# A change to a kernel

A Trainium2 kernel in raw Bass. Each change is traced through the code before it is run; then its result is given, and at the end why.

## The inputs

The reference program's inputs, by name, type and shape:

~~~text
x: float32 [8, 256, 128]
ctx_1024: float32 [8, 1601, 128]
L0_xattn_Wq: float32 [128, 1024]
L0_xattn_Wk: float32 [128, 1024]
L0_xattn_Wv: float32 [128, 1024]
L0_xattn_Wo: float32 [1024, 128]
L0_ffn_gate_weight: float32 [8, 128]
L0_ffn_W1: float32 [8, 128, 512]
L0_ffn_b1: float32 [8, 512]
L0_ffn_W2: float32 [8, 512, 128]
L0_ffn_b2: float32 [8, 128]
L0_ffn_Ws1: float32 [128, 512]
L0_ffn_bs1: float32 [512]
L0_ffn_Ws2: float32 [512, 128]
L0_ffn_bs2: float32 [128]
L1_xattn_Wq: float32 [128, 128]
L1_xattn_bq: float32 [128]
L1_xattn_Wk: float32 [128, 128]
L1_xattn_bk: float32 [128]
L1_xattn_Wv: float32 [128, 128]
L1_xattn_bv: float32 [128]
L1_xattn_Wr: float32 [128, 128]
L1_xattn_br: float32 [128]
L1_ffn_base_W: float32 [128, 128]
L1_ffn_base_b: float32 [128]
L1_ffn_shared_A: float32 [16, 128]
L1_ffn_shared_B: float32 [128, 16]
L1_ffn_routed_A: float32 [6, 16, 128]
L1_ffn_routed_B: float32 [6, 128, 16]
L1_ffn_router_W: float32 [6, 128]
L1_ffn_router_b: float32 [6]
~~~

## The kernel

This version passes the check below. Parts that the changes do not touch are left out, as marked.

~~~python
import concourse.bass as bass
from concourse import mybir
from contextlib import ExitStack
import math
F32 = mybir.dt.float32
F32R = mybir.dt.float32r
BF16 = mybir.dt.bfloat16
U32 = mybir.dt.uint32
ACT = mybir.ActivationFunctionType
ALU = mybir.AluOpType
AX = mybir.AxisListType
P = 128
B, S, D = 8, 256, 128
N = 1601
H, HD = 16, 64
NC = -(-N // P)
LAST = N - (NC - 1) * P
TILES = B * S // P
# ... lines 19 to 22 left out
def f32(ap):
    return ap.bitcast(F32)
# ... lines 25 to 59 left out
class MoeTensors:
    def __init__(self, nc, es, E, F):
        def sb(name, shape, dt=F32):
            return es.enter_context(nc.sbuf_tensor("m_" + name, shape, dt))
        FC = F // P
        self.ROWS = FC * (E + 1) + (E + 1) + E
        self.K = [sb("K_hi", [P, 2, NC * P], F32R), sb("K_lo", [P, 2, NC * P], F32R)]
        self.xT = [k[:, :, :].rearrange("p a n -> p (a n)")[:, 0:B * S] for k in self.K]
        self.W1 = [sb("W1_hi0", [P, F], F32R), sb("W1_lo0", [P, F], F32R)]
        self.W2 = [sb("W2_hi0", [P, F], F32R), sb("W2_lo0", [P, F], F32R)]
        self.smallT = sb("smallT", [P, self.ROWS])
# ... lines 71 to 76 stand in the diff
            return es.enter_context(nc.sbuf_tensor("f_" + name, shape, dt))
        ER = E * RK
# ... lines 79 to 82 left out
        self.xT = sb("xT", [P, B * S])
# ... lines 84 to 91 left out
def attention_0(nc, x, ctx_in, wq, wk, wv, wo, moe_small, ws1, ws2, M, XS, ident):
    GROUPS = 4
    PAIRS = H // 2 // GROUPS
    STEPS = NC
    STAGES = GROUPS * B
    PIECES = [(0, 402), (402, 400), (802, 400), (1202, 400)]
    K_PIECES = PIECES[:3] + [(1202, NC * P - 1202)]
# ... lines 99 to 117 left out
        return 0 if kind in ("pv", "recip", "shift", "scan", "xn", "stat", "aggr", "rstd", "scale") else 1
# ... lines 119 to 127 left out
        first, middle, last = [[[] for _ in range(STEPS)] for _ in range(3)]
# ... lines 129 to 198 left out
        return sum(uses(kind) for slot in slots for _, kind, _ in slot)
# ... lines 200 to 205 left out
    def numbered(slots, use):
        out = []
        for slot in slots:
            row = []
            for s, kind, i in slot:
                row.append((s, kind, i, use if uses(kind) else None))
                use += uses(kind)
            out.append(row)
        return out
# ... lines 215 to 218 left out
    with ExitStack() as es:
        def sb(name, shape, dt=F32):
            return es.enter_context(nc.sbuf_tensor("a_" + name, shape, dt))
        def sem(name):
            return es.enter_context(nc.semaphore("a_" + name))
        c_nat = sb("c_nat", [P, NC, D])
        cT = [[sb(f"cT_{part}{i}", [P, NC * P], F32R) for part in ("hi", "lo")] for i in range(2)]
# ... lines 226 to 231 left out
        Wq = [sb("Wq_hi", [P, H * HD], F32R), sb("Wq_lo", [P, H * HD], F32R)]
# ... lines 233 to 266 left out
        Sc = es.enter_context(nc.psum_tensor("a_scores", [P, 2, PAIRS * S], F32))
        PV = es.enter_context(nc.psum_tensor("a_pv", [P, 2, PAIRS * S], F32))
        X = es.enter_context(nc.psum_tensor("a_work", [P, BANKS, 512], F32))
        x_loaded, rest_loaded, c_loaded = sem("x_loaded"), sem("rest_loaded"), sem("c_loaded")
# ... lines 271 to 279 left out
        consts, pick_ready = sem("consts"), sem("pick_ready")
# ... lines 281 to 354 left out
            def body(it, c):
                b = c // GROUPS + 1
                if c % GROUPS == 0 and (it is not None or 0 < b < B) and c > 0:
                    taken(sp, it, items_of(plan(proj_plan(c - 1)), c - 1, ("proj",))[0])
                    load_residual(at(it, 2, b), b % 2)
                if c % GROUPS == 2 and (it is not None or b + 1 < B):
                    taken(sp, it, items_of(plan(c), b, ("cxT",))[0])
                    sp.nop(nofuse=True)
                    sp.wait_ge(col_done, at(it, 4, 2 * b + 2))
                    load_context(at(it, 2, b + 1))
# ... lines 365 to 377 left out
            def link(ins):
                chain[0] += 1
                ins.then_inc(pool_chain, 1)
                pool.wait_ge(pool_chain, chain[0])
# ... lines 382 to 441 left out
        def _(pe):
            def split_product(out, a, b, cols_a, cols_b):
                nc.tensor.matmul(out, a[0][:, cols_a], b[0][:, cols_b], start=True, stop=False)
                nc.tensor.matmul(out, a[0][:, cols_a], b[1][:, cols_b], start=False, stop=False)
                return nc.tensor.matmul(out, a[1][:, cols_a], b[0][:, cols_b], start=False, stop=True)
# ... lines 447 to 464 left out
            def item(it, s, kind, i, use):
# ... lines 466 to 521 left out
                elif kind == "ml":
                    all_taken(pe, None, items_of(plan(STAGES - 1), STAGES, ("mT",))[0:i + 1])
                    taken(pe, None, items_of(plan(STAGES - 1), STAGES, ("mw",))[0])
                    E = M.gwT[0].shape[1]
# ... lines 526 to 565 left out
            def body(it, c):
                for j, slot in enumerate(plan(c)):
                    if j + 1 < STEPS:
                        scores(it, c, j + 1)
                    elif has_next(it, c):
                        scores(it, c + 1, 0)
                    for s, kind, i, use in slot:
                        if kind == "pv":
                            pv(it, *previous(c, j))
                            pv(it, c, j)
                        elif use is not None:
                            item(it, s, kind, i, use)
# ... lines 578 to 648 left out
            def exp(it, c, j):
                act.wait_ge(scores_done, steps_of(it, c, j + 1))
                if j == 0 and c % GROUPS == 0:
                    act.wait_ge(col_done, at(it, 4, 2 * (c // GROUPS) + 2))
                if c > 0 or j >= 4:
                    act.wait_ge(pv_done, steps_of(it, c, j - 3))
                    added = c * (STEPS - 1) + max(j - 4, 1) if j >= 4 else (c - 1) * (STEPS - 1) + j + STEPS - 4
                    act.wait_ge(den_added, at(it, (STEPS - 1) * TURN, added))
                nc.scalar.activation(probs[:, buffer(c, j), :].rearrange("p (o n) -> p o n", o=2), Sc[:, :, :], ACT.Exp,
                                     bias=mask_col[:, c // GROUPS % 2, j:j + 1]).then_inc(probs_done, 1)
# ... lines 659 to 686 left out
        def _(dve):
            chain = [0]
            def link(ins):
                chain[0] += 1
                ins.then_inc(dve_chain, 1)
                dve.wait_ge(dve_chain, chain[0])
# ... lines 693 to 720 left out
            def item(it, s, kind, i, use):
# ... lines 722 to 820 left out
                elif kind == "ml":
                    n = len(m_tiles(i))
                    E = M.gwT[0].shape[1]
# ... lines 824 to 826 left out
            def body(it, c):
                for j, slot in enumerate(plan(c)):
                    if c == 0 and j == STD_STEP + 2:
                        dve.wait_ge(rest_std, 1)
                        nc.vector.reciprocal(stats[:, 1, REST], stats[:, 1, REST]).then_inc(rest_std, 1)
                    if c == 0 and j == STEPS - 1:
                        dve.wait_ge(xn_all, 1)
                    for s, kind, i, use in slot:
                        item(it, s, kind, i, use)
            for s, kind, i, use in prologue_items():
                item(None, s, kind, i, use)
            stages(dve, body)
# ... lines 839 to 845 stand in the diff
    FC = F // P
# ... lines 847 to 851 left out
    LATE = slice(TILES - 2, TILES)
    NORMED, LOGITS = 3, 5
    ROUND_AT = [10 + 3 * r for r in range(ROUNDS)]
# ... lines 855 to 860 stand in the diff
        def sem(name):
            return es.enter_context(nc.semaphore("m_" + name))
# ... lines 863 to 865 left out
        xT, smallT, gwT, logits, bit_steps = M.xT, M.smallT, M.gwT, M.logits, M.bit_steps
# ... lines 867 to 882 left out
        before = sb("before", [P, P], BF16)
# ... lines 884 to 896 left out
        Y = es.enter_context(nc.psum_tensor("m_y", [P, 2, 512], F32))
        R = es.enter_context(nc.psum_tensor("m_route", [P, 2, 512], F32))
        found = R[:, 1, 300:301].bitcast(U32)
        threshold = sb("threshold", [P, 1])
        w_loaded = [sem("w_loaded0"), sem("w_loaded1")]
        consts = sem("consts")
        dve_chain = sem("dve_chain")
        var_ready, std_ready, xn_ready = sem("var_ready"), sem("std_ready"), sem("xn_ready")
        xT_filled, xT_hi_done, xT_done = sem("xT_filled"), sem("xT_hi_done"), sem("xT_done")
# ... lines 906 to 911 left out
        w_split = sem("w_split")
# ... lines 913 to 926 stand in the diff
            if it is not None or c * STEPS + k >= 4:
# ... lines 928 to 932 left out
        def _(sp):
            def load_weights(c, up, down):
                sp.dma_start(w1_raw[:, c % 2, :], up).then_inc(w_loaded[c % 2], 16)
                sp.dma_start(w2_raw[:, c % 2, :].rearrange("p (k d) -> p k d", d=D),
                             down.rearrange("(k p) d -> p k d", p=P)).then_inc(w_loaded[c % 2], 16)
# ... lines 938 to 947 left out
            def body(it, c):
                e = at(it, 2, c)
                if it is not None or c > 1:
                    sp.wait_ge(w_split, at(it, 8, 4 * c - 4))
                    load_weights(c + 1, w1[e, :, :], w2[e, :, :])
                if it is not None or c > 1:
                    sp.wait_ge(y_taken, at(it, 2 * TG, c * TG))
                if it is None and c == 2:
                    sp.wait_ge(raw_scaled, TG)
# ... lines 957 to 971 stand in the diff
                raw, W = ((w1_raw, W1), (w2_raw, W2))[n]
                if n == 0:
                    pool.wait_ge(w_loaded[c % 2], at(it, 32, 32 * ((c + 1) // 2)))
# ... lines 975 to 979 left out
                nc.gpsimd.tensor_tensor(W[c % 2][1][:, :], raw[:, c % 2, :], f32(W[c % 2][0][:, :]),
                                        ALU.subtract).then_inc(w_split, 1)
            def body(it, c):
# ... lines 983 to 988 left out
                if it is None and c == 2:
                    for tg in range(TG):
# ... lines 991 to 1002 stand in the diff
        @block.tensor
        def _(pe):
            def late_transposes():
# ... lines 1006 to 1008 left out
                last.then_inc(xT_filled, 1)
            def late_logits():
                pe.wait_ge(xT_done, 1)
                for t in range(2):
                    out, cols = R[:, 0, t * E:(t + 1) * E], slice((TILES - 2 + t) * P, (TILES - 1 + t) * P)
# ... lines 1014 to 1028 left out
            def down(it, c, k):
# ... lines 1030 to 1033 left out
                out, W, cols = Y[:, tg % 2, :], W2[c % 2], slice(fc * P, (fc + 1) * P)
# ... lines 1035 to 1038 left out
            def body(it, c):
                for k in range(STEPS):
                    up(it, c, k)
                    if it is None and c < 2:
                        routing(2 * (c * STEPS + k))
                    if k >= LAG:
                        down(it, c, k - LAG)
                    elif c > 0:
# ... lines 1047 to 1052 stand in the diff
                if g == LOGITS:
                    late_logits()
                if g in ROUND_AT:
                    pe.wait_ge(counted, 3 * (ROUND_AT.index(g) + 1))
                    nc.tensor.matmul(R[:, 1, 0:3], ones_b[:, :], above[:, :], start=True, stop=True)\
                      .then_inc(summed, 1)
                if g == TIES:
                    pe.wait_ge(ties_ready, 2)
                    nc.tensor.matmul(R[:, 0, 0:1], ones_b[:, :], n_greater[:, :], start=True, stop=True)
                    nc.tensor.matmul(R[:, 0, P:2 * P], ones_b[:, :], equal[:, :], start=True, stop=True)
                    nc.tensor.matmul(R[:, 0, 2 * P:3 * P], before[:, :], equal[:, :], start=True,
                                     stop=True).then_inc(ties_summed, 1)
# ... lines 1065 to 1071 stand in the diff
            pe.wait_ge(added, E * TG)
# ... lines 1073 to 1078 left out
        def _(act):
            act.wait_ge(var_ready, 1)
            nc.scalar.activation(stats[:, :, 1], stats[:, :, 1], ACT.Sqrt).then_inc(std_ready, 1)
            act.wait_ge(xT_filled, 1)
            nc.scalar.activation(xT[0][:, (TILES - 2) * P:T], R[:, 1, 0:2 * P], ACT.Copy).then_inc(xT_hi_done, 1)
# ... lines 1084 to 1100 left out
        def _(dve):
            chain = [0]
            def link(ins):
                chain[0] += 1
                ins.then_inc(dve_chain, 1)
                dve.wait_ge(dve_chain, chain[0])
# ... lines 1107 to 1113 left out
            for t in range(2):
                nc.vector.tensor_scalar(xn[:, t, :], XS[:, TILES - 2 + t, :], stats[:, t, 0:1], stats[:, t, 1:2],
                                        ALU.subtract, ALU.mult).then_inc(xn_ready, 1)
            dve.wait_ge(xT_hi_done, 1)
# ... lines 1118 to 1123 left out
            nc.vector.tensor_tensor(logits[:, :, :], logits[:, :, :], bc(top[:, 0, :], E), ALU.subtract).then_inc(centred, 1)
            dve.wait_ge(exped, 1)
            link(nc.vector.tensor_reduce(top[:, 1, :], logits[:, :, :], AX.X, ALU.add))
            link(nc.vector.reciprocal(top[:, 1, :], top[:, 1, :]))
# ... lines 1128 to 1134 stand in the diff
                for j in range(3):
                    nc.vector.tensor_scalar(junk[:, j, :], flat, f32(candidates[:, j:j + 1]), None, ALU.is_ge, ALU.add,
# ... lines 1137 to 1195 left out
            def body(it, c):
                for k in range(STEPS):
# ... lines 1198 to 1200 left out
                    if it is None and c == 2 and k in RAW_AT:
                        tg = RAW_AT.index(k)
# ... lines 1203 to 1205 left out
                        nc.vector.tensor_tensor(raw_y[:, tg, :], raw_y[:, tg, :], gate_rows[:, 1, tg * 512:(tg + 1) * 512],
                                                ALU.mult).then_inc(raw_scaled, 1)
# ... lines 1208 to 1211 left out
                    if k % FC == FC - 1:
                        if k >= FC:
                            take_y(it, c, k // FC - 1)
                        elif c > 0:
# ... lines 1216 to 1221 stand in the diff
                dve.wait_ge(accT_filled, g + 1)
# ... lines 1223 to 1236 stand in the diff
        return 2 * (c > 0) + 8 * (c + 1 < STAGES) + 8 * (c + 2 < STAGES) + EARLY // 4 * (c + 1 == STAGES)
    def numbered(items, use):
        out = []
        for c, kind, i in items:
            takes = kind in ("cT", "angle", "max", "den", "proj", "fT")
# ... lines 1242 to 1253 stand in the diff
        slots = [[] for _ in range(SLOTS)]
# ... lines 1255 to 1274 left out
        use, out = first_use(c), []
        for slot in slots:
            row = [(kind, i, use) for _, kind, i, use in numbered([(c, kind, i) for kind, i in slot], use)]
# ... lines 1278 to 1280 left out
    with ExitStack() as es:
        def sb(name, shape, dt=F32):
            return es.enter_context(nc.sbuf_tensor("b_" + name, shape, dt))
        def sem(name):
            return es.enter_context(nc.semaphore("b_" + name))
        xn = sb("xn", [P, TILES, D])
        parts = sb("parts", [P, TILES, 6])
# ... lines 1288 to 1306 stand in the diff
        maxes = sb("maxes", [P, 2, 8])
# ... lines 1308 to 1314 left out
        ones_b = sb("ones_b", [P, P], BF16)
# ... lines 1316 to 1334 stand in the diff
        den_added, norm_done = sem("den_added"), sem("norm_done")
# ... lines 1336 to 1339 left out
        def filled(eng, it, use):
            eng.wait_ge(bank_full[use % 2], at(it, TURN // 2, use // 2 + 1))
        def taken(eng, it, use):
            eng.wait_ge(bank_free[use % 2], at(it, TURN // 2, use // 2 + 1))
# ... lines 1344 to 1360 left out
        def rows_of(j, k):
            return LAST if 2 * j + k == NC - 1 else P
        def chunks_of(j):
# ... lines 1364 to 1375 stand in the diff
                sp.dma_start(dst[0:LAST, NC - 1, :], ctx_in[b, (NC - 1) * P:N, :]).then_inc(loaded, 16)
# ... lines 1377 to 1385 stand in the diff
                if angles:
                    load_for_transposes(it, c + 2)
                if c > 0 and maxima:
                    sp.wait_ge(pv_done, step_of(it, c, 0))
                    load(c_nat[:, (c + 1) % 2, :, :], at(it, 2, c + 1), c_loaded[(c + 1) % 2])
            stages(sp, body)
            for dst, src in ffn_loads:
# ... lines 1393 to 1399 stand in the diff
                s, (off, w) = prep_of(c, "k_hi"), PIECES[i]
                pool.wait_ge(k_hi_done, at(it, 8, 4 * s + i + 1))
                nc.gpsimd.tensor_tensor(K[s % 2][1][:, off:off + w], cosT[:, i, :w],
                                        f32(K[s % 2][0][:, off:off + w]), ALU.subtract).then_inc(k_lo_done, 1)
            def body(it, c):
                slots = the_plan(it, c)
                for j in range(STEPS):
                    if 0 < j < STEPS - 1:
                        add_probs(it, c, j)
                    for kind, i, use in slots[2 * j] + slots[2 * j + 1]:
                        if kind == "k_hi":
                            k_low(it, c, i)
            def add_probs(it, c, j):
# ... lines 1413 to 1420 left out
                nc.gpsimd.tensor_tensor(den[:, :], first, probs[:, j % 4, :], ALU.add).then_inc(den_added, 1)
            for c, kind, i, use in PROLOGUE:
                if kind == "k_hi":
                    k_low(None, c, i)
# ... lines 1425 to 1454 stand in the diff
                    taken(pe, it, use - 2)
                out = X[:, bank, :]
                if kind == "cT":
                    pe.wait_ge(c_in_loaded, at(it, 64, 32 * (s + 1)))
# ... lines 1459 to 1461 left out
                elif kind == "angle":
                    off, w = PIECES[i]
                    last = split_product(out[:, :w], Wkr, cT, slice(0, D), slice(off, off + w))
                elif kind == "max":
                    off, w = PIECES[i % 4]
# ... lines 1467 to 1520 left out
            def body(it, c):
                tail, maxima, angles = flags(it, c)
                slots = the_plan(it, c)
                for j in range(STEPS):
                    for k in range(2):
# ... lines 1526 to 1529 left out
                            qk(it, c + 1, j + 2 - STEPS, k)
# ... lines 1531 to 1557 stand in the diff
                    filled(act, it, use)
                    w = min(4, NC - 4 * i) * P
                    nc.scalar.activation(cT[0][:, i * 512:i * 512 + w], X[:, use % 2, :w], ACT.Copy)\
                      .then_inc(c_hi_done, 1)
                elif kind == "cos":
                    w = PIECES[i][1]
                    act.wait_ge(angle_steps, at(it, 24, 12 * s + 3 * i + 3))
# ... lines 1565 to 1580 left out
            def exp(it, c, j):
# ... lines 1582 to 1590 left out
                rows, cols = rows_of(j, 0) if chunks_of(j) == 1 else P, chunks_of(j) * S
                nc.scalar.activation(probs[0:rows, j % 4, 0:cols], Sc[0:rows, j % 4, 0:cols], ACT.Exp)\
                  .then_inc(probs_done, 1)
            def body(it, c):
                tail, maxima, angles = flags(it, c)
                slots = the_plan(it, c)
                for j in range(STEPS):
                    if j + 1 < STEPS:
                        exp(it, c, j + 1)
                    elif maxima:
                        exp(it, c + 1, 0)
# ... lines 1602 to 1610 stand in the diff
            chain = [0]
            def link(ins):
                chain[0] += 1
# ... lines 1614 to 1636 stand in the diff
                dve.wait_ge(qs_ready, at(it, 4, 2 * s + 1))
                nc.vector.tensor_tensor(Qs[s % 2][1][:, :], rows, f32(Qs[s % 2][0][:, :]), ALU.subtract)\
                  .then_inc(qs_ready, 1)
            def item(it, c, kind, i, use):
# ... lines 1641 to 1644 left out
                elif kind == "cT":
                    w = min(4, NC - 4 * i) * P
                    cols = slice(i * 512, i * 512 + w)
# ... lines 1648 to 1710 left out
                elif kind == "fscale":
                    for t in range(4 * i, 4 * i + 4):
                        nc.vector.tensor_scalar(FT.xn[:, t, :], XS[:, t, :], FT.stats[:, t, 0:1], FT.stats[:, t, 1:2],
                                                ALU.subtract, ALU.mult).then_inc(f_scaled, 1)
# ... lines 1715 to 1717 left out
            def body(it, c):
# ... lines 1719 to 1726 stand in the diff
def ffn_1(nc, E, RK, FT, XS, ident, out):
    ER = E * RK
    T = B * S
    ROWS = ER + E
    with ExitStack() as es:
        def sb(name, shape, dt=F32):
            return es.enter_context(nc.sbuf_tensor("f_" + name, shape, dt))
        def sem(name):
            return es.enter_context(nc.semaphore("f_" + name))
        xn, parts, stats, xT = FT.xn, FT.parts, FT.stats, FT.xT
# ... lines 1737 to 1752 left out
        consts, dve_chain = sem("consts"), sem("dve_chain")
        var_ready, std_ready, xn_ready = sem("var_ready"), sem("std_ready"), sem("xn_ready")
        small_filled, small_done, wb_filled, wb_done = sem("small_filled"), sem("small_done"), sem("wb_filled"), sem("wb_done")
        xT_filled, xT_done = sem("xT_filled"), sem("xT_done")
# ... lines 1757 to 1856 left out
            def link(ins):
                chain[0] += 1
                ins.then_inc(dve_chain, 1)
                dve.wait_ge(dve_chain, chain[0])
# ... lines 1861 to 1909 left out
def two_layers(nc, x, ctx_1024, L0_xattn_Wq, L0_xattn_Wk, L0_xattn_Wv, L0_xattn_Wo, L0_ffn_gate_weight, L0_ffn_W1,
# ... lines 1911 to 1914 left out
    with ExitStack() as es:
        XS = es.enter_context(nc.sbuf_tensor("tokens", [P, TILES, D], F32))
        ident = es.enter_context(nc.sbuf_tensor("ident", [P, P], F32))
        E, F = L0_ffn_W1.shape[0], L0_ffn_W1.shape[2]
        FC = F // P
        B2, GW = FC * (E + 1), FC * (E + 1) + E + 1
        M = MoeTensors(nc, es, E, F)
        moe_small = [(slice(0, FC), L0_ffn_bs1.rearrange("(k p) -> k p", p=P)),
                     (slice(FC, B2), L0_ffn_b1.rearrange("e (k p) -> (e k) p", p=P)),
                     (slice(B2, B2 + 1), L0_ffn_bs2.rearrange("(a d) -> a d", a=1)),
# ... lines 1925 to 1931 stand in the diff
        ffn_loads = [(FT.small[ER:FT.ROWS, :], L1_ffn_router_W),
                     (FT.small[0:ER, :], L1_ffn_routed_A.rearrange("e r d -> (e r) d")),
                     (FT.base[:, :], L1_ffn_base_W), (FT.sa[:, :], L1_ffn_shared_A), (FT.sbn[:, :], L1_ffn_shared_B),
# ... lines 1935 to 1942 stand in the diff
        'L1_xattn_bq', 'L1_xattn_Wk', 'L1_xattn_bk', 'L1_xattn_Wv', 'L1_xattn_bv', 'L1_xattn_Wr', 'L1_xattn_br',
# ... lines 1944 to 1946 left out
def kernel(**inputs):
# ... lines 1948 to 1953 left out
    for name in _INS:
        a = _np.ascontiguousarray(inputs[name])
        arrays[f"in_{name}_dram"] = a
        args.append(nc.dram_tensor(f"in_{name}_dram", a.shape, _mybir.dt.from_np(a.dtype), kind="ExternalInput").ap())
    for i, (shape, dtype) in enumerate(_OUTS):
        dt = _mybir.dt.from_np(_np.dtype(dtype))
        args.append(nc.dram_tensor(f"out_{i}_dram", shape, dt, kind="ExternalOutput").ap())
# ... lines 1961 to 1963 left out
~~~

## The check

Each version is built for the chip and then run in the instruction-level simulator with its race detector on. The run must end, and the outputs must be finite and agree with the reference within bounds. A version can fail by a data race, a semaphore race, a deadlock, NaN or inf, wrong values, a read of memory that it has not written, or a refusal by the build. The simulator fills memory that was never written with NaN and refuses most reads of bytes that still belong to an earlier tile. The race detector takes semaphore waits and drains, with what follows from them, as order. Queue order serves between TensorE's matmuls and transposes, except in the row-tile case below; on another engine it does not order a compute instruction's write after an earlier compute instruction's read, whatever the distance. It also counts as data races, when nothing orders them, two engines on one PSUM bank and 32-partition quadrant, reads included; two matmuls from different row tiles of one tiling mode into one bank and quadrant; and two Pool instructions in which different Q7 cores both read or both write the same 16 partitions, the cores being counted from each operand's start partition. A wait on an engine's compute instruction covers its earlier compute instructions. Most reads of SBUF or PSUM bytes last written under another tensor's name are refused, padding included.

## Change 1, to the kernel above

~~~diff
--- before.py
+++ after.py
@@ -71,6 +71,28 @@
         self.gwT = [sb("gwT_hi", [P, E], F32R), sb("gwT_lo", [P, E], F32R)]
         self.logits = sb("logits", [P, TILES, E])
         self.bit_steps = sb("bit_steps", [P, MOE_ROUNDS, 3], U32)
+PIECES_1 = [(0, 402), (402, 400), (802, 400), (1202, 400)]
+ROUND = float(3 << 22)
+class ContextTensors:
+    def __init__(self, nc, es):
+        def sb(name, shape, dt=F32):
+            return es.enter_context(nc.sbuf_tensor("b_" + name, shape, dt))
+        def sem(name):
+            return es.enter_context(nc.semaphore("b_" + name))
+        self.w_raw = sb("w_raw", [P, 4, D])
+        self.wkT = sb("wkT", [P, D])
+        self.Wq = [sb("Wq_hi", [P, D], F32R), sb("Wq_lo", [P, D], F32R)]
+        self.Wkr = [sb("Wkr_hi", [P, D], F32R), sb("Wkr_lo", [P, D], F32R)]
+        self.b_rows = sb("b_rows", [3, D])
+        self.b_cols = sb("b_cols", [P, 3])
+        self.bv_row = sb("bv_row", [1, D])
+        self.turn = sb("turn", [P, 2])
+        self.c_in = sb("c_in", [P, NC, D])
+        self.cT = [sb("cT_hi", [P, NC * P], F32R), sb("cT_lo", [P, NC * P], F32R)]
+        self.turns = sb("turns", [P, 4, 402])
+        self.whole = sb("whole", [P, 4, 402])
+        self.w_loaded, self.c_in_loaded = sem("w_loaded"), sem("c_in_loaded")
+        self.c_hi_done, self.angle_steps = sem("c_hi_done"), sem("angle_steps")
 class FfnTensors:
     def __init__(self, nc, es, E, RK):
         def sb(name, shape, dt=F32):
@@ -839,7 +861,7 @@
             for i in range(4):
                 item(None, STAGES - 1, "recip", i, None)
             item(None, STAGES - 1, "proj", 0, first_use(STAGES) + 1)
-def moe_0(nc, w1, w2, M, XS, ident):
+def moe_0(nc, w1, w2, M, next_loads, ctx_in, CT, XS, ident):
     E, F = w1.shape[0], w1.shape[2]
     T = B * S
     TOPK = T * 2
@@ -855,6 +877,8 @@
     TIES, GATES = ROUND_AT[-1] + 3, ROUND_AT[-1] + 5
     POOL_CUTS = STEPS + 8
     RAW_AT = range(6, 10)
+    PREPARED = [("wT", 0), ("wkr", 0)] + [("cT", i) for i in range(4)] + [("angle", i) for i in range(4)]
+    PREPARE_AT = {(E - 1, 2 + 2 * n) if n < 7 else (E, 2 * (n - 7)): item for n, item in enumerate(PREPARED)}
     with ExitStack() as es:
         def sb(name, shape, dt=F32):
             return es.enter_context(nc.sbuf_tensor("m_" + name, shape, dt))
@@ -913,14 +937,16 @@
         up_done, gelu_done, hi_done, lo_done = sem("up_done"), sem("gelu_done"), sem("hi_done"), sem("lo_done")
         down_done, y_taken, added = sem("down_done"), sem("y_taken"), sem("added")
         accT_filled, accT_added = sem("accT_filled"), sem("accT_added")
+        prep_full, prep_taken, wkT_done, wkr_steps = sem("prep_full"), sem("prep_taken"), sem("wkT_done"), sem("wkr_steps")
         block = es.enter_context(nc.Block())
         def experts(eng, body):
             for c in range(4):
                 body(None, c)
-            with eng.Fori(0, E // 2 - 2) as it:
+            with eng.Fori(0, E // 2 - 3) as it:
                 for c in (4, 5):
                     body(it, c)
-            body(None, E)
+            for c in range(E - 2, E + 1):
+                body(None, c)
         def step_of(it, c, k):
             return at(it, 2 * STEPS, c * STEPS + k)
         def cut(engine, waiting, it, c, k):
@@ -957,15 +983,22 @@
                 load_gate(c + 1, e)
             for c in (1, 2, 3):
                 body(None, c)
+            for dst, src in next_loads:
+                sp.dma_start(dst, src).then_inc(CT.w_loaded, 16)
+            sp.wait_ge(consts, 1)
+            sp.dma_start(CT.c_in[:, 0:NC - 1, :],
+                         ctx_in[0, 0:(NC - 1) * P, :].rearrange("(c p) d -> p c d", p=P)).then_inc(CT.c_in_loaded, 16)
+            sp.dma_start(CT.c_in[0:LAST, NC - 1, :], ctx_in[0, (NC - 1) * P:N, :]).then_inc(CT.c_in_loaded, 16)
             with sp.Fori(0, E // 2 - 2) as it:
                 for c in (4, 5):
                     body(it, c)
         @block.gpsimd
         def _(pool):
+            nc.gpsimd.memset(CT.c_in[:, NC - 1, :], 0.0).then_inc(consts, 1)
             nc.gpsimd.memset(ones_b[:, :], 1.0).then_inc(consts, 1)
             nc.gpsimd.memset(before[:, :], 1.0).then_inc(consts, 1)
             nc.gpsimd.memset(zeros[:, :], 0.0).then_inc(consts, 1)
-            pool.wait_ge(consts, 3)
+            pool.wait_ge(consts, 4)
             nc.gpsimd.affine_select(out=before[:, :], in_=before[:, :], compare_op=ALU.is_gt, fill=0.0,
                                     base=0, pattern=[[1, P]], channel_multiplier=-1).then_inc(consts, 1)
             def split(it, c, n):
@@ -991,12 +1024,30 @@
                         cols = acc[:, tg * 512:(tg + 1) * 512]
                         pool.wait_ge(raw_scaled, tg + 1)
                         nc.gpsimd.tensor_tensor(cols, cols, raw_y[:, tg, :], ALU.add).then_inc(added, 1)
+                if c == E - 1 and it is None:
+                    query_weights()
                 if c >= 2:
                     for tg in range(TG):
+                        if c == E and tg > 0:
+                            finish_turns(tg - 1)
                         cols = acc[:, tg * 512:(tg + 1) * 512]
                         pool.wait_ge(y_taken, at(it, 2 * TG, c * TG + tg + 1))
                         pool.wait_ge(added, at(it, 2 * TG, (c - 2) * TG + tg + 1))
                         nc.gpsimd.tensor_tensor(cols, cols, gated[:, tg % 2, :], ALU.add).then_inc(added, 1)
+                if c == E and it is None:
+                    finish_turns(3)
+            def query_weights():
+                pool.wait_ge(CT.w_loaded, 128)
+                nc.gpsimd.tensor_copy(CT.Wq[0][:, :], CT.w_raw[:, 0, :]).then_inc(wkr_steps, 1)
+                pool.wait_ge(wkr_steps, 1)
+                nc.gpsimd.tensor_tensor(CT.Wq[1][:, :], CT.w_raw[:, 0, :], f32(CT.Wq[0][:, :]), ALU.subtract)\
+                  .then_inc(wkr_steps, 1)
+            def finish_turns(i):
+                t, n = CT.turns[:, i, :PIECES_1[i][1]], CT.whole[:, i, :PIECES_1[i][1]]
+                pool.wait_ge(CT.angle_steps, 3 * i + 1)
+                nc.gpsimd.tensor_tensor(t, t, n, ALU.subtract).then_inc(CT.angle_steps, 1)
+                pool.wait_ge(CT.angle_steps, 3 * i + 2)
+                nc.gpsimd.tensor_scalar(t, t, 0.5, -0.5, ALU.min, ALU.max).then_inc(CT.angle_steps, 1)
             for n in range(2):
                 split(None, 1, n)
             experts(pool, body)
@@ -1047,6 +1098,33 @@
                         down(it, c - 1, STEPS + k - LAG)
                     if it is None and c < 2:
                         routing(2 * (c * STEPS + k) + 1)
+                    if it is None and (c, k) in PREPARE_AT:
+                        prepare(*PREPARE_AT[c, k])
+            def prepare(kind, i):
+                use = PREPARED.index((kind, i))
+                if use >= 2:
+                    pe.wait_ge(prep_taken, use - 1)
+                out = R[:, use % 2, :]
+                if kind == "wT":
+                    pe.wait_ge(CT.w_loaded, 128)
+                    nc.tensor.transpose(out[:, 0:D], CT.w_raw[:, 1, :], ident[:, :])
+                    last = nc.tensor.transpose(out[:, D:D + 3], CT.b_rows[:, :], ident[0:3, 0:3])
+                elif kind == "wkr":
+                    pe.wait_ge(wkT_done, 2)
+                    nc.tensor.matmul(out[:, 0:D], CT.wkT[:, :], CT.w_raw[:, 2, :], start=True, stop=True)
+                    last = nc.tensor.matmul(out[:, D:D + 1], CT.w_raw[:, 2, :], CT.b_cols[:, 1:2], start=True, stop=True)
+                elif kind == "cT":
+                    pe.wait_ge(CT.c_in_loaded, 32)
+                    for ch in range(4 * i, min(4 * i + 4, NC)):
+                        last = nc.tensor.transpose(out[:, ch % 4 * P:(ch % 4 + 1) * P], CT.c_in[:, ch, :], ident[:, :])
+                elif kind == "angle":
+                    off, w = PIECES_1[i]
+                    cols = slice(off, off + w)
+                    pe.wait_ge(prep_taken, PREPARED.index(("cT", 3)) + 1)
+                    nc.tensor.matmul(out[:, :w], CT.Wkr[0][:, :], CT.cT[0][:, cols], start=True, stop=False)
+                    nc.tensor.matmul(out[:, :w], CT.Wkr[0][:, :], CT.cT[1][:, cols], start=False, stop=False)
+                    last = nc.tensor.matmul(out[:, :w], CT.Wkr[1][:, :], CT.cT[0][:, cols], start=False, stop=True)
+                last.then_inc(prep_full, 1)
             def routing(g):
                 if g == NORMED:
                     late_transposes()
@@ -1065,7 +1143,7 @@
                 if g == GATES:
                     pe.wait_ge(gate_ready, 1)
                     nc.tensor.transpose(R[:, 1, P:2 * P], gate[:, :], ident[:, :]).then_inc(gateT_filled, 1)
-            pe.wait_ge(consts, 4)
+            pe.wait_ge(consts, 5)
             experts(pe, body)
             for k in range(STEPS - LAG, STEPS):
                 down(None, E, k)
@@ -1128,7 +1206,7 @@
             link(nc.vector.tensor_tensor(scores[:, :, :].rearrange("p e t -> p t e"), logits[:, :, :],
                                          bc(top[:, 1, :], E), ALU.mult))
             flat = scores[:, :, :].rearrange("p e t -> p (e t)")
-            dve.wait_ge(consts, 4)
+            dve.wait_ge(consts, 5)
             link(nc.vector.memset(found, 0))
             link(nc.vector.tensor_copy(candidates[:, :], bit_steps[:, 0, :]))
             def count():
@@ -1216,6 +1294,38 @@
                             take_y(it, c - 1, TG - 1)
                     if it is None and c < 2:
                         routing(2 * g + 1)
+                    if it is None and (c, k) in PREPARE_AT:
+                        prepare(*PREPARE_AT[c, k])
+            def prepare(kind, i):
+                use = PREPARED.index((kind, i))
+                out = R[:, use % 2, :]
+                dve.wait_ge(prep_full, use + 1)
+                if kind == "wT":
+                    nc.vector.tensor_copy(CT.wkT[:, :], out[:, 0:D]).then_inc(wkT_done, 1)
+                    nc.vector.tensor_copy(CT.b_cols[:, :], out[:, D:D + 3]).then_inc(wkT_done, 1)
+                    dve.wait_ge(wkT_done, 2)
+                    dve.nop(nofuse=True).then_inc(prep_taken, 1)
+                elif kind == "wkr":
+                    link(nc.vector.tensor_copy(CT.Wkr[0][:, :], out[:, 0:D]))
+                    link(nc.vector.tensor_tensor(CT.turn[:, 0:1], out[:, D:D + 1], CT.b_cols[:, 2:3], ALU.add))
+                    link(nc.vector.tensor_scalar(CT.turn[:, 1:2], CT.turn[:, 0:1], 1.0 / (2.0 * math.pi), 0.25, ALU.mult,
+                                                 ALU.add))
+                    nc.vector.tensor_tensor(CT.Wkr[1][:, :], out[:, 0:D], f32(CT.Wkr[0][:, :]), ALU.subtract)\
+                      .then_inc(prep_taken, 1)
+                elif kind == "cT":
+                    w = min(4, NC - 4 * i) * P
+                    cols = slice(i * 512, i * 512 + w)
+                    nc.vector.tensor_copy(CT.cT[0][:, cols], out[:, :w]).then_inc(CT.c_hi_done, 1)
+                    dve.wait_ge(CT.c_hi_done, i + 1)
+                    nc.vector.tensor_tensor(CT.cT[1][:, cols], out[:, :w], f32(CT.cT[0][:, cols]), ALU.subtract)\
+                      .then_inc(prep_taken, 1)
+                elif kind == "angle":
+                    w = PIECES_1[i][1]
+                    t, n = CT.turns[:, i, :w], CT.whole[:, i, :w]
+                    nc.vector.tensor_scalar(t, out[:, :w], 1.0 / (2.0 * math.pi), CT.turn[:, 1:2], ALU.mult, ALU.add)\
+                      .then_inc(prep_taken, 1)
+                    dve.wait_ge(prep_taken, use + 1)
+                    nc.vector.tensor_scalar(n, t, ROUND, ROUND, ALU.add, ALU.subtract).then_inc(CT.angle_steps, 1)
             experts(dve, body)
             take_y(None, E, TG - 1)
             for g in range(4):
@@ -1223,14 +1333,13 @@
                 rows = XS[:, 4 * g:4 * g + 4, :]
                 nc.vector.tensor_tensor(rows, rows, U[:, g, :].rearrange("p (t d) -> p t d", d=D), ALU.add)\
                   .then_inc(accT_added, 1)
-def attention_1(nc, ctx_in, wq, bq, wk, bk, wv, bv, wr, br, ffn_loads, FT, XS, ident):
+def attention_1(nc, ctx_in, ffn_loads, CT, FT, XS, ident):
     STEPS = (NC + 1) // 2
     SLOTS = 2 * STEPS
     STAGES = B
-    PIECES = [(0, 402), (402, 400), (802, 400), (1202, 400)]
+    PIECES = PIECES_1
     EARLY = TILES - 4
     TWO_PI = 6.2831850
-    ROUND = float(3 << 22)
     def prep_of(c, kind):
         return c + 2 if kind in ("cT", "angle") else c + 1
     def uses_of(c):
@@ -1242,12 +1351,11 @@
             out.append((c, kind, i, use if takes else None))
             use += takes
         return out
-    PROLOGUE = numbered([(-2, kind, i) for kind in ("cT", "angle") for i in range(4)] +
-                        [(-1, kind, i) for kind in ("cos", "k_hi") for i in range(4)] +
-                        [(-1, "max", i) for i in range(8)] + [(-1, "shift", 0)] +
-                        [(-1, kind, i) for kind in ("cT", "angle") for i in range(4)], 0)
+    PROLOGUE = numbered([(-1, kind, i) for kind in ("cos", "k_hi") for i in range(4)] +
+                        [(-1, "max", i) for i in range(8)] + [(-1, "shift", 0)], 0)
+    NEXT_CONTEXT = numbered([(-1, kind, i) for kind in ("cT", "angle") for i in range(4)], 8)
     def first_use(c):
-        return 24 + sum(map(uses_of, range(c)))
+        return 16 + sum(map(uses_of, range(c)))
     COS, K_HI, MAX, SHIFT = [1, 1, 1, 1], [3, 4, 5, 6], [4, 5, 6, 7, 8, 8, 9, 9], 9
     TRANSPOSE, ANGLE = [6, 7, 9, 10], [9, 10, 11, 12]
     def plan(c, tail, maxima, angles):
@@ -1288,19 +1396,9 @@
         stats = sb("stats", [P, TILES, 2])
         xT = [sb("xT_hi", [P, B * S], F32R), sb("xT_lo", [P, B * S], F32R)]
         Qf = sb("Qf", [P, B * S])
-        w_raw = sb("w_raw", [P, 4, D])
-        wkT = sb("wkT", [P, D])
-        Wq = [sb("Wq_hi", [P, D], F32R), sb("Wq_lo", [P, D], F32R)]
-        Wkr = [sb("Wkr_hi", [P, D], F32R), sb("Wkr_lo", [P, D], F32R)]
-        b_rows = sb("b_rows", [3, D])
-        b_cols = sb("b_cols", [P, 3])
-        bv_row = sb("bv_row", [1, D])
-        turn = sb("turn", [P, 2])
-        c_in = sb("c_in", [P, NC, D])
+        w_raw, Wq, Wkr, b_cols, bv_row, turn = CT.w_raw, CT.Wq, CT.Wkr, CT.b_cols, CT.bv_row, CT.turn
+        c_in, cT, turns, whole = CT.c_in, CT.cT, CT.turns, CT.whole
         c_nat = sb("c_nat", [P, 2, NC, D])
-        cT = [sb("cT_hi", [P, NC * P], F32R), sb("cT_lo", [P, NC * P], F32R)]
-        turns = sb("turns", [P, 4, 402])
-        whole = sb("whole", [P, 4, 402])
         cosT = sb("cosT", [P, 4, 402])
         K = [[sb(f"K_{part}{i}", [P, NC * P], F32R) for part in ("hi", "lo")] for i in range(2)]
         Qs = [[sb(f"Qs_{part}{i}", [P, S], F32R) for part in ("hi", "lo")] for i in range(2)]
@@ -1316,19 +1414,16 @@
         Sc = es.enter_context(nc.psum_tensor("b_scores", [P, 4, 512], F32))
         PV = es.enter_context(nc.psum_tensor("b_pv", [P, 2, 512], F32))
         X = es.enter_context(nc.psum_tensor("b_work", [P, 2, 512], F32))
-        w_loaded, c_in_loaded, c_loaded = sem("w_loaded"), sem("c_in_loaded"), [sem("c_loaded0"), sem("c_loaded1")]
+        c_in_loaded, c_loaded = CT.c_in_loaded, [sem("c_loaded0"), sem("c_loaded1")]
         consts, dve_chain = sem("consts"), sem("dve_chain")
         row_stats = sem("row_stats")
         var_ready, std_ready, xn_ready = sem("var_ready"), sem("std_ready"), sem("xn_ready")
-        wT_filled, wT_done = sem("wT_filled"), sem("wT_done")
-        wkr_filled, w_ready = sem("wkr_filled"), sem("w_ready")
         xT_filled, xT_hi_done, xT_done = sem("xT_filled"), sem("xT_hi_done"), sem("xT_done")
         q_filled, q_done = sem("q_filled"), sem("q_done")
         bank_full = [sem("bank0_full"), sem("bank1_full")]
         bank_free = [sem("bank0_free"), sem("bank1_free")]
         qs_ready = sem("qs_ready")
-        c_hi_done = sem("c_hi_done")
-        angle_steps = sem("angle_steps")
+        c_hi_done, angle_steps = CT.c_hi_done, CT.angle_steps
         cos_done, k_hi_done, k_lo_done = sem("cos_done"), sem("k_hi_done"), sem("k_lo_done")
         shift_steps = sem("shift_steps")
         scores_done, probs_done, pv_done = sem("scores_done"), sem("probs_done"), sem("pv_done")
@@ -1364,12 +1459,6 @@
             return min(2, NC - 2 * j)
         @block.sync
         def _(sp):
-            for i, w in enumerate((wq, wk, wr, wv)):
-                sp.dma_start(w_raw[:, i, :], w).then_inc(w_loaded, 16)
-            for i, b in enumerate((bq, bk, br)):
-                sp.dma_start(b_rows[i:i + 1, :], b.rearrange("(a d) -> a d", a=1)).then_inc(w_loaded, 16)
-            sp.dma_start(bv_row[:, :], bv.rearrange("(a d) -> a d", a=1)).then_inc(w_loaded, 16)
-            sp.wait_ge(consts, 1)
             def load(dst, b, loaded):
                 sp.dma_start(dst[:, 0:NC - 1, :],
                              ctx_in[b, 0:(NC - 1) * P, :].rearrange("(c p) d -> p c d", p=P)).then_inc(loaded, 16)
@@ -1377,9 +1466,8 @@
             def load_for_transposes(it, s):
                 sp.wait_ge(c_hi_done, at(it, 8, 4 * s))
                 load(c_in[:, :, :], at(it, 2, s), c_in_loaded)
-            load(c_in[:, :, :], 0, c_in_loaded)
+            load_for_transposes(None, 1)
             load(c_nat[:, 0, :, :], 0, c_loaded[0])
-            load_for_transposes(None, 1)
             load(c_nat[:, 1, :, :], 1, c_loaded[1])
             def body(it, c):
                 tail, maxima, angles = flags(it, c)
@@ -1393,7 +1481,6 @@
                 sp.dma_start(dst, src).then_inc(FT.loaded, 16)
         @block.gpsimd
         def _(pool):
-            nc.gpsimd.memset(c_in[:, NC - 1, :], 0.0).then_inc(consts, 1)
             nc.gpsimd.memset(ones[:, :], 1.0).then_inc(consts, 1)
             nc.gpsimd.memset(ones_b[:, :], 1.0).then_inc(consts, 1)
             def k_low(it, c, i):
@@ -1425,30 +1512,27 @@
             stages(pool, body)
         @block.tensor
         def _(pe):
-            pe.wait_ge(w_loaded, 128)
-            nc.tensor.transpose(X[:, 0, 0:D], w_raw[:, 1, :], ident[:, :])
-            nc.tensor.transpose(X[:, 0, D:D + 3], b_rows[:, :], ident[0:3, 0:3]).then_inc(wT_filled, 1)
-            pe.wait_ge(wT_done, 2)
-            nc.tensor.matmul(X[:, 1, 0:D], wkT[:, :], w_raw[:, 2, :], start=True, stop=True)
-            nc.tensor.matmul(X[:, 1, D:D + 1], w_raw[:, 2, :], b_cols[:, 1:2], start=True, stop=True)\
-              .then_inc(wkr_filled, 1)
-            for g in range(4):
+            def split_product(out, a, b, cols_a, cols_b, stop=True):
+                nc.tensor.matmul(out, a[0][:, cols_a], b[0][:, cols_b], start=True, stop=False)
+                nc.tensor.matmul(out, a[0][:, cols_a], b[1][:, cols_b], start=False, stop=False)
+                return nc.tensor.matmul(out, a[1][:, cols_a], b[0][:, cols_b], start=False, stop=stop)
+            def transposes(g):
                 pe.wait_ge(xn_ready, 4 * (g + 1))
                 for t in range(4):
                     last = nc.tensor.transpose(Sc[:, g, t * P:(t + 1) * P], xn[:, 4 * g + t, :], ident[:, :])
                 last.then_inc(xT_filled, 1)
-            pe.wait_ge(w_ready, 2)
-            def split_product(out, a, b, cols_a, cols_b, stop=True):
-                nc.tensor.matmul(out, a[0][:, cols_a], b[0][:, cols_b], start=True, stop=False)
-                nc.tensor.matmul(out, a[0][:, cols_a], b[1][:, cols_b], start=False, stop=False)
-                return nc.tensor.matmul(out, a[1][:, cols_a], b[0][:, cols_b], start=False, stop=stop)
-            for g in range(4):
+            def queries(g):
                 pe.wait_ge(xT_done, g + 1)
                 if g >= 2:
                     pe.wait_ge(q_done, g - 1)
                 split_product(PV[:, g % 2, :], Wq, xT, slice(0, D), slice(g * 512, (g + 1) * 512)).then_inc(q_filled, 1)
-            pe.wait_ge(w_ready, 5)
-            pe.wait_ge(q_done, 4)
+            transposes(0)
+            transposes(1)
+            queries(0)
+            transposes(2)
+            transposes(3)
+            for g in range(1, 4):
+                queries(g)
             def item(it, c, kind, i, use):
                 bank, s = use % 2, prep_of(c, kind)
                 if use >= 2:
@@ -1531,27 +1615,22 @@
                         for kind, i, use in slots[2 * j + k]:
                             if use is not None:
                                 item(it, c, kind, i, use)
-            pe.wait_ge(consts, 3)
+            pe.wait_ge(consts, 2)
             for c, kind, i, use in PROLOGUE:
                 if use is not None:
                     item(None, c, kind, i, use)
             for j in range(2):
                 for k in range(2):
                     qk(None, 0, j, k)
+            pe.wait_ge(q_done, 4)
+            for c, kind, i, use in NEXT_CONTEXT:
+                item(None, c, kind, i, use)
             stages(pe, body)
             for n, kind in enumerate(("den", "proj")):
                 item(None, STAGES, kind, 0, first_use(STAGES) + n)
         @block.scalar
         def _(act):
             layer_norm_on_scalar(nc, act, stats, var_ready, std_ready)
-            for g in range(4):
-                act.wait_ge(xT_filled, g + 1)
-                nc.scalar.activation(xT[0][:, g * 512:(g + 1) * 512], Sc[:, g, :], ACT.Copy).then_inc(xT_hi_done, 1)
-            act.wait_ge(wT_done, 2)
-            for g in range(4):
-                act.wait_ge(q_filled, g + 1)
-                nc.scalar.activation(Qf[:, g * 512:(g + 1) * 512], PV[:, g % 2, :], ACT.Identity, bias=b_cols[:, 0:1])\
-                  .then_inc(q_done, 1)
             def item(it, c, kind, i, use):
                 s = prep_of(c, kind)
                 if kind == "cT":
@@ -1602,9 +1681,29 @@
                     for slot in slots[2 * j:2 * j + 2]:
                         for kind, i, use in slot:
                             item(it, c, kind, i, use)
-            for c, kind, i, use in PROLOGUE:
+            def x_high(g):
+                act.wait_ge(xT_filled, g + 1)
+                nc.scalar.activation(xT[0][:, g * 512:(g + 1) * 512], Sc[:, g, :], ACT.Copy).then_inc(xT_hi_done, 1)
+            def queries(g):
+                act.wait_ge(q_filled, g + 1)
+                nc.scalar.activation(Qf[:, g * 512:(g + 1) * 512], PV[:, g % 2, :], ACT.Identity, bias=b_cols[:, 0:1])\
+                  .then_inc(q_done, 1)
+            def prologue(wanted):
+                for c, kind, i, use in PROLOGUE:
+                    if kind == wanted:
+                        item(None, c, kind, i, use)
+            prologue("cos")
+            x_high(0)
+            x_high(1)
+            prologue("k_hi")
+            queries(0)
+            x_high(2)
+            x_high(3)
+            for g in range(1, 4):
+                queries(g)
+            exp(None, 0, 0)
+            for c, kind, i, use in NEXT_CONTEXT:
                 item(None, c, kind, i, use)
-            exp(None, 0, 0)
             stages(act, body)
         @block.vector
         def _(dve):
@@ -1614,23 +1713,13 @@
                 ins.then_inc(dve_chain, 1)
                 dve.wait_ge(dve_chain, chain[0])
             layer_norm(nc, dve, link, XS, xn, parts, stats, row_stats, var_ready, std_ready, xn_ready)
-            dve.wait_ge(wT_filled, 1)
-            nc.vector.tensor_copy(wkT[:, :], X[:, 0, 0:D]).then_inc(wT_done, 1)
-            nc.vector.tensor_copy(b_cols[:, :], X[:, 0, D:D + 3]).then_inc(wT_done, 1)
-            link(nc.vector.tensor_copy(Wq[0][:, :], w_raw[:, 0, :]))
-            nc.vector.tensor_tensor(Wq[1][:, :], w_raw[:, 0, :], f32(Wq[0][:, :]), ALU.subtract).then_inc(w_ready, 2)
-            dve.wait_ge(wkr_filled, 1)
-            link(nc.vector.tensor_copy(Wkr[0][:, :], X[:, 1, 0:D]))
-            nc.vector.tensor_tensor(Wkr[1][:, :], X[:, 1, 0:D], f32(Wkr[0][:, :]), ALU.subtract).then_inc(w_ready, 1)
-            link(nc.vector.tensor_tensor(turn[:, 0:1], X[:, 1, D:D + 1], b_cols[:, 2:3], ALU.add))
-            nc.vector.tensor_scalar(turn[:, 1:2], turn[:, 0:1], 1.0 / (2.0 * math.pi), 0.25, ALU.mult, ALU.add)\
-              .then_inc(w_ready, 2)
-            for g in range(4):
+            def x_low(g):
                 cols = slice(g * 512, (g + 1) * 512)
                 dve.wait_ge(xT_hi_done, g + 1)
                 nc.vector.tensor_tensor(xT[1][:, cols], Sc[:, g, :], f32(xT[0][:, cols]), ALU.subtract).then_inc(xT_done, 1)
-            dve.wait_ge(q_done, 4)
-            dve.wait_ge(w_ready, 5)
+            for g in range(4):
+                x_low(g)
+            dve.wait_ge(q_done, 1)
             def take_q(it, s):
                 rows = Qf[:, bass.ds(at(it, 2 * S, s * S), S)]
                 nc.vector.tensor_copy(Qs[s % 2][0][:, :], rows).then_inc(qs_ready, 1)
@@ -1719,8 +1808,9 @@
                 for slot in the_plan(it, c):
                     for kind, i, use in slot:
                         item(it, c, kind, i, use)
-            for c, kind, i, use in PROLOGUE:
+            for c, kind, i, use in PROLOGUE + NEXT_CONTEXT:
                 item(None, c, kind, i, use)
+            dve.wait_ge(q_done, 4)
             stages(dve, body)
             for n, (kind, use) in enumerate((("den", first_use(STAGES)), ("norm", None), ("proj", first_use(STAGES) + 1))):
                 item(None, STAGES, kind, 0, use)
@@ -1925,7 +2015,12 @@
                      (slice(B2 + 1, GW), L0_ffn_b2), (slice(GW, M.ROWS), L0_ffn_gate_weight)]
         attention_0(nc, x, ctx_1024, L0_xattn_Wq, L0_xattn_Wk, L0_xattn_Wv, L0_xattn_Wo, moe_small, L0_ffn_Ws1,
                     L0_ffn_Ws2, M, XS, ident)
-        moe_0(nc, L0_ffn_W1, L0_ffn_W2, M, XS, ident)
+        CT = ContextTensors(nc, es)
+        next_loads = [(CT.w_raw[:, i, :], w) for i, w in enumerate((L1_xattn_Wq, L1_xattn_Wk, L1_xattn_Wr, L1_xattn_Wv))]
+        next_loads += [(CT.b_rows[i:i + 1, :], row.rearrange("(a d) -> a d", a=1))
+                       for i, row in enumerate((L1_xattn_bq, L1_xattn_bk, L1_xattn_br))]
+        next_loads.append((CT.bv_row[:, :], L1_xattn_bv.rearrange("(a d) -> a d", a=1)))
+        moe_0(nc, L0_ffn_W1, L0_ffn_W2, M, next_loads, ctx_1024, CT, XS, ident)
         RE, RK = L1_ffn_routed_A.shape[0], L1_ffn_routed_A.shape[1]
         ER = RE * RK
         FT = FfnTensors(nc, es, RE, RK)
@@ -1935,8 +2030,7 @@
                      (FT.rb[:, :, :], L1_ffn_routed_B.rearrange("e o r -> o e r")),
                      (FT.rbT[ER:ER + 1, :], L1_ffn_base_b.rearrange("(a d) -> a d", a=1)),
                      (FT.router_col[ER:FT.ROWS, :], L1_ffn_router_b.rearrange("(d a) -> d a", a=1))]
-        attention_1(nc, ctx_1024, L1_xattn_Wq, L1_xattn_bq, L1_xattn_Wk, L1_xattn_bk, L1_xattn_Wv, L1_xattn_bv,
-                    L1_xattn_Wr, L1_xattn_br, ffn_loads, FT, XS, ident)
+        attention_1(nc, ctx_1024, ffn_loads, CT, FT, XS, ident)
         ffn_1(nc, RE, RK, FT, XS, ident, out)
 _INS = ['x', 'ctx_1024', 'L0_xattn_Wq', 'L0_xattn_Wk', 'L0_xattn_Wv', 'L0_xattn_Wo', 'L0_ffn_gate_weight', 'L0_ffn_W1',
         'L0_ffn_b1', 'L0_ffn_W2', 'L0_ffn_b2', 'L0_ffn_Ws1', 'L0_ffn_bs1', 'L0_ffn_Ws2', 'L0_ffn_bs2', 'L1_xattn_Wq',
~~~

### Trace

1. The diff in order.
- `ContextTensors` allocates `w_raw`, `wkT`, `Wq`, `Wkr`, `c_in`, `cT`, `turns`, `whole` and four semaphores, outside the blocks.
- `moe_0` gains `PREPARED` (10 items) and `PREPARE_AT`. `experts` runs a loop two items shorter and unrolls E-2, E-1 and E.
- SP issues eight weight loads and two context loads. Pool gains a `c_in` memset, `query_weights` and `finish_turns`; `consts` waits rise by one.
- PE and DVE gain `prepare`, on banks `R[:, 0]` and `R[:, 1]`, with `prep_full`, `prep_taken`, `wkT_done`, `CT.c_hi_done` and `CT.angle_steps`.
- `attention_1` loses that work. `PROLOGUE` is cut, `NEXT_CONTEXT` added, `first_use` starts at 16, and the queries and transposes are reordered.
- `two_layers` builds `CT` and passes it on.

2. `experts`: the items were 0..3, then 4..E-1 in the loop, then E. They are now 0..3, 4..E-3, then E-2, E-1, E. The same items run. SP keeps its own loop `Fori(0, E // 2 - 2)` over 4..E-1, which loads c+1 up to E. The shown tests on `it is None` use c < 2 or c == 2, so the unrolled items do not hit them. Pool lines 983 to 988 are left out, so their condition cannot be judged.

3. Weights and context. SP posts 8 loads of 16, so `w_loaded` reaches 128, which both PE and Pool await. `c_in`: the memset of chunk 12 is Pool's first increment of `consts`, and SP waits for 1 before loading; the second load covers 65 rows (1601 - 1536) and the rest stay zero. PE awaits `c_in_loaded` 32. Each byte read by the transposes is written under its own name.

4. Banks of `R`. Could use 2 overwrite use 0 too early? `pe.wait_ge(prep_taken, use - 1)` gives 1 for use 2. For `wT`, DVE waits for `wkT_done` 2 before its nop increments `prep_taken`, so both reads of bank 0 are complete. For `wkr` the last read of bank 1 carries the increment, and the linked reads before it are complete. Use 9 awaits 8, that is uses 0 to 7. Angle items also await `prep_taken` 6, which covers all `cT` writes and both `Wkr` halves. The matmul destinations are at most 512 columns of one bank. This closes.

5. DVE's angle work: `t` is written with `prep_taken`, DVE waits for `use + 1`, then writes `n` with `.then_inc(CT.angle_steps, 1)`. So each angle item gives exactly one DVE increment. Nothing in this item waits for Pool's part of the previous piece.

6. Pool's `finish_turns(i)`: wait for 3i + 1, subtract in place with +1, wait for 3i + 2, clamp in place with +1. The numbering assumes that the increments alternate as DVE, Pool, Pool for each piece. Does anything enforce this?

7. The positions by hand. n = 6 (angle 0) sits at (E-1, 14). n = 7, 8, 9 sit at (E, 0), (E, 2), (E, 4). DVE therefore adds its four increments by k = 4 of item E. Pool calls `finish_turns(0)` in item E at tg = 1, after the tg = 0 addition, which awaits `y_taken` at E·TG + 1. That value is the take of item E, tg 0: `take_y(it, c, k // FC - 1)` at k % FC == FC - 1 with k >= FC, so k = 2·FC - 1. The slots up to (E-1, 14) need STEPS of at least 15; with TG = 4 groups of 512 tokens and k walking FC per group, FC is 4 or more and this k is 7 or more.

8. So the take comes after k = 4 in DVE's program. A wait on an engine's compute instruction covers its earlier compute instructions, so `angle_steps` is 4 before `finish_turns(0)` starts. Its wait for 1 passes properly. The subtract is issued; its increment will make 5. Then `pool.wait_ge(CT.angle_steps, 2)` is tested against 4 and passes at once. It was meant to cover the subtract.

9. Can another line order the clamp after the subtract? The clamp `nc.gpsimd.tensor_scalar(t, t, 0.5, -0.5, ...)` reads and writes the bytes that `tensor_tensor(t, t, n)` writes. Between them stands only that wait. Pool's queue order does not serve as order in the check. The Trainium skill's GPSIMD page also says that completion gates only what waits on the instruction's semaphore. Both operands cover the same partitions per core, so silicon may well return right values, yet the detector has no edge.

10. The later pieces. Piece 1: waits for 4 (met by DVE alone) and 5 (Pool's first subtract suffices), again not its own subtract. Piece 2: waits 7 and 8; with 4 + 4 earlier increments, 8 is reached without its subtract. Piece 3: waits 10 and 11; 4 + 6 = 10 come earlier, so 11 does require its own subtract. Three of the four pieces lack the order, on every schedule.

11. Is it rather a semaphore race? The DVE increments are all ordered before Pool's by the `y_taken` wait, and Pool's own come from one engine. The value 2 is thus reached by fixed, earlier DVE increments; no ambiguity about which one meets it is seen. The consequence is an unordered read and write of `CT.turns`.

12. `attention_1`: `PROLOGUE` takes banks in `max` only (uses 0 to 7), `NEXT_CONTEXT` uses 8 to 15, and `first_use` starts at 16, which agrees. `load_for_transposes(None, 1)` awaits `c_hi_done` 4, which the four copies in `moe_0` supply. Total `angle_steps` ends at 4 + 8 = 12, as the cos waits expect. The order on PE, `queries(0)` after two transposes, needs `xT_done` 1, which DVE gives after ACT's `x_high(0)`; ACT's cos items come first and await only the earlier block. No cycle is visible in the printed lines. The growth of SBUF inside `moe_0` is about 39 KiB per partition, with the total not formable from the printed allocations.

13. Weighing: the wait in `finish_turns` is satisfied by DVE's running ahead, for pieces 0 to 2, on every schedule. The subtract and the clamp of `CT.turns[:, 0, :]` on Pool then have nothing between them. The forecast is a data race in SBUF; a report as a semaphore race, because two engines share `angle_steps`, is the second possibility. Space is the remaining unknown.

Verdict before the run: it fails with a data race (chance of passing: 7 in 100).

### Result

The version failed with a data race.

~~~text
RaceCondition: Single-core race (core 0)
READ(b_turns) without proper synchronization with prior op WRITE(b_turns) which is Pool instruction #590, but this READ is only synchronized with Pool instructions through #587.
Prior Instruction I-24775 :  PL TensorTensor wait:S[b_angle_steps]>=1 out=[dt.float32@b_turns_set:[[1608, 128], [1, 402]]] in=[dt.float32@b_turns_set:[[1608, 128], [1, 402]], dt.float32@b_whole_set:[[1608, 128], [1, 402]]] op=AluOpType.subtract  update:S[b_angle_steps]++1
Current Instruction I-24777 :  PL TensorScalarPtr wait:S[b_angle_steps]>=2 out=[dt.float32@b_turns_set:[[1608, 128], [1, 402]]] in=[dt.float32@b_turns_set:[[1608, 128], [1, 402]], 0.5, -0.5] op0=AluOpType.min reverse0=False op1=AluOpType.max reverse1=False apply_transpose=False is_tensor_scalar_addr=False is_scalar_tensor_tensor=False is_tensor_tensor_scan=False negate_second_output=False  update:S[b_angle_steps]++1
~~~

## Trying a fix

Step 8 found it: Pool's clamp I-24777 waits for `b_angle_steps` >= 2, which DVE's increments already meet, so subtract #590 (I-24775) lies beyond the ordered #587. A repair can count DVE's four first; making DVE wait for Pool would deadlock through `y_taken`.

~~~diff
--- before.py
+++ after.py
@@ -1045,7 +1045,7 @@
             def finish_turns(i):
                 t, n = CT.turns[:, i, :PIECES_1[i][1]], CT.whole[:, i, :PIECES_1[i][1]]
-                pool.wait_ge(CT.angle_steps, 3 * i + 1)
+                pool.wait_ge(CT.angle_steps, 2 * i + 4)
                 nc.gpsimd.tensor_tensor(t, t, n, ALU.subtract).then_inc(CT.angle_steps, 1)
-                pool.wait_ge(CT.angle_steps, 3 * i + 2)
+                pool.wait_ge(CT.angle_steps, 2 * i + 5)
                 nc.gpsimd.tensor_scalar(t, t, 0.5, -0.5, ALU.min, ALU.max).then_inc(CT.angle_steps, 1)
             for n in range(2):
~~~

DVE's four increments plus Pool's 2i earlier ones make 2i + 4, so 2i + 5 needs the piece's own subtract, and the next first wait needs its clamp. DVE reaches four without Pool's turns work, and the total stays 12, as the cos waits expect. The main risk is a second fault in the reordered `attention_1`, parts of which are left out; the run had not been shown to reach it. Passing is more likely than not. Chance of passing: 77 in 100.

The patched version passed the check.

The run confirms the order inside `finish_turns` and shows no second fault in the simulator; the patched version was not run on a chip. The patch cures the fault. Piece 0's subtract now waits for all four angle items, which gives up an overlap that the `y_taken` wait likely excluded already. That link, behind the try's "DVE's four" and "would deadlock", is inferred from calls of the left-out `take_y`; the message bears out only that DVE's increments had met the count of 2.

## Why change 1 failed

A wait for a count orders only what the count cannot be reached without. The check takes no Pool queue order instead. Before the change `moe_0` had no such pair; in `attention_1` the steps of the angle work are left out, so what ordered them there is not shown.

On a chip harm is unclear: both operands have the same partitions, so each Q7 core reads what it wrote itself. The Trainium skill's GPSIMD page warns of partitions written by a different core.

The trace in hindsight. Steps 6 to 9 decided it. The message confirms the unordered subtract and clamp of piece 0, the only one 402 wide; it does not show the count of 4.

Step 10 holds on a recount, given 4 from DVE: before its own subtract, piece 0 has 4 against 2, piece 1 has 6 against 5, piece 2 has 8 against 8, piece 3 has 10 against 11. A number in step 12 is off: the printed shapes of `ContextTensors` come to 38,484 bytes, about 37.6 KiB per partition, not 39; the verdict does not rest on it.

Step 7 inferred TG, whose value is not printed, and FC, which the print does give (512 // 128 = 4); the take after k = 4 rests on that and on left-out `take_y`. Step 2's sentence on the shown `it is None` tests fits only the lines that stood before; the diff adds tests such as `if c == E - 1 and it is None:` that the unrolled items do meet. Steps 2 and 12 rested partly on left-out lines; the patched version's pass settles space and deadlock for the simulator.

To carry over. Where one semaphore is counted by two engines, check that a producer cannot run ahead and supply the count that a wait meant for the other engine's instruction.
